# A change to a kernel

A Trainium2 kernel in raw Bass. Each change is traced through the code before it is run; then its result is given, and at the end why.

## The inputs

The reference program's inputs, by name, type and shape:

~~~text
L0_attn_x: float32 [4, 1024, 512]
L0_attn_conv_w: float32 [512, 1, 4]
L0_attn_conv_b: float32 [512]
L0_attn_xproj_w: float32 [160, 512]
L0_attn_dtproj_w: float32 [512, 128]
L0_attn_dtproj_b: float32 [512]
L0_attn_A_log: float32 [512, 16]
L0_attn_D_skip: float32 [512]
L0_ffn_Wg1: float32 [8, 512]
L0_ffn_Wg2: float32 [8, 8]
L0_ffn_Wup: float32 [8, 256, 512]
L0_ffn_bup: float32 [8, 256]
L0_ffn_Wdown: float32 [8, 512, 256]
L0_ffn_bdown: float32 [8, 512]
L0_c: float32 [4, 512]
L0_wmod: float32 [512, 3072]
~~~

## The kernel

This version passes the check below. Parts that the changes do not touch are left out, as marked.

~~~python
import concourse.bass as bass
from concourse import mybir
from contextlib import ExitStack
from collections import Counter
T, D, NS, NC = 4096, 512, 16, 8
CT, FT = 512, 256
NE, NM = 8, 16
NF = 2 * NC
W = 4 * NS
NDA, NDB, NG = 2, 4, 3
NH, NWD = 3, 3
LAG = 6
F0 = 24
EMPTIED = {"rows": ("mod", "mod"), "gbrows": ("gbcp", "gb0"), "tr": ("hm", "hm"),
           "bcp": ("bct", "bct"), "ct": ("ctm", "ctm"), "dtp": ("dtt", "dtt"), "dz": ("m", "m"),
           "ftr": ("fev", "fev"), "r1": ("r12", "tg"), "r2": ("r22", "lg"), "r5": ("r52", "stt"),
           "flip": ("acc", "acc")}
ATTENTION = {
    "ldx": -5, "sta": (7, 9, 11, 13), "nma": 15, "stb": (17, 19, 21, 23), "rsa": 25, "pad": 19, "xn": (27, 29, 29, 31), "tr": (31, 35, 39, 43),
    "hm": (33, 37, 41, 45), "u3": (35, 39, 43, 47), "hc": 47, "ldxp": 47, "lddt": 65, "bcp": 61, "bcq": (63, 67, 69),
    "bct": 71, "bw": 73, "ct": 73, "ctm": 75, "dtp": 71, "dtq": (75, 77, 79), "dtt": 81, "ug": (83, 85, 87, 89),
    "dz": (89, 93, 97, 101), "ab": (91, 95, 99, 103), "m": (91, 95, 99, 103), "ex": (93, 97, 101, 105), "ln": 107,
    "del": (109, 113, 117, 121), "du": (111, 115, 119, 123), "ud": (113, 117, 121, 125)}
TAPS = [(37, 0, 2, None), (41, 0, 1, None), (45, 1, 2, None), (47, 0, 0, 45), (49, 2, 2, None), (51, 1, 1, 49),
        (53, 3, 2, None), (55, 2, 1, 53), (57, 1, 0, None), (59, 3, 1, 57), (61, 2, 0, None), (63, 3, 0, 61)]
ROUTER = {
# ... lines 27 to 35 left out
PAIR = {"sr": -4, "wd": -4, "up": (0, 2), "th": (4, 4), "ys": (4, 4), "t1": (6, 6), "g": (8, 10), "dn": (12, 14),
        "to": (16, 16), "fin": (18, 18), "out": (20, 20), "gbl": 18, "xa": 22}
FAST = {"sr": -4, "wd": -4, "up": (0, 2), "th": (4, 4), "ys": (4, 4), "t1": (4, 4), "g": (6, 8), "dn": (10, 10),
        "to": (16, 16), "fin": (18, 18), "out": (20, 20), "gbl": 18, "xa": 22}
PAIRS = [49 + 8 * p for p in range(16)]
FAST_PAIRS = [49 + 6 * p for p in range(16)]
TAIL_PAIRS = [49 + 8 * p for p in range(16)]
FIRST = ((7, ("gbclamp",)), (17, ("rows", 4)), (19, ("mod", 4)), (21, ("rows", 3)), (23, ("mod", 3)), (25, ("late",)),
         (41, ("xa", 1, 0)), (41, ("xa", 1, 1)), (43, ("xa", 2, 1)), (45, ("gbl", 0)))
SKIP0 = ((2, 6), (3, 8), (0, 14), (1, 18))
SKIP = ((2, 0), (3, 6), (0, 14), (1, 18))
def attention_places(c):
    at = []
    for what, places in ATTENTION.items():
        if what == "ldx" and c < 2:
# ... lines 51 to 60 left out
def router_places(cs):
    at = []
    for what, places in ROUTER["even" if cs % 2 == 0 else "last" if cs // 2 == NC - 2 else "odd"].items():
        if isinstance(places, tuple):
            at += [(h, (what, cs, i)) for i, h in enumerate(places)]
        else:
            at.append((places, (what, cs)))
    return at
# ... lines 69 to 72 left out
    at = [(b + pair["sr"], ("sr", cs, p)), (b + pair["wd"], ("wd", cs, p))]
    for what in ("up", "th", "ys", "t1", "g"):
# ... lines 75 to 78 left out
        for what in ("to", "fin", "out"):
# ... lines 80 to 85 left out
def head():
# ... lines 87 to 89 left out
    a += [("hc", 0), ("ldxp", 0), ("ldb",), ("rows", 2)] + [("conv", 0, dt, tap) for _, dt, tap, _ in TAPS]
    a += [("lddt", 0), ("mod", 2), ("bcp", 0), ("dtp", 0)]
    a += [(what, 0, kk) for kk in (1, 2, 3) for what in ("bcq", "dtq")]
    a += [("bct", 0), ("dtt", 0), ("bw", 0), ("br", 0, 0), ("br", 0, 1), ("ct", 0), ("ctm", 0)]
    for dt in range(4):
        a += [("dz", 0, dt), ("ab", 0, dt), ("m", 0, dt), ("ex", 0, dt)]
    a += [("gbrows",), ("gbcp",), ("ldx", 1), ("wu", 0), ("wu", 1), ("ldc",), ("ln", 0)]
    a += [("del", 0, 0), ("du", 0, 0), ("da", 0, 0, 0), ("dbu", 0, 0, 0), ("del", 0, 1), ("du", 0, 1), ("dbu", 0, 0, 1)]
    return a
def schedule():
    places = {}
    def place(h, task):
        places.setdefault(h, []).append(task)
    for dt in range(4):
        if dt > 1:
            place(1, ("del", 0, dt))
            place(1, ("du", 0, dt))
        place(3 + 2 * (dt // 2), ("ud", 0, dt))
    for h, task in FIRST:
        place(h, task)
    for i in range(8):
        place(8 * i + 9, ("whi", i))
        place(8 * i + 11, ("wlo", i, 0))
        place(8 * i + 13, ("wlo", i, 1))
        if i > 1:
            place(8 * i - 3, ("wu", i))
    for c in range(1, NC):
        for h, task in attention_places(c):
            place(2 * W * (c - 1) + h, task)
    for cs in range(NF):
        for h, task in router_places(cs):
            place(2 * W * (cs // 2 + 1) + h, task)
    for cs in range(NF):
        for p in range(NE):
            for h, task in ffn_places(cs, p):
                place(2 * W * (cs // 2 + 1) + h, task)
    for c in range(0, NC, 2):
        for n in range(NS):
            place(2 * W * c + 8 * n + 11, ("st", c, n))
    turns, sums = {}, {}
    for i in range(W * NC):
        c, n, j = i // W, i // 4 % NS, i % 4
        turns.setdefault(i + LAG, []).append(("flip", c, n, j))
    for c in range(NC):
        for j, h in SKIP if c else SKIP0:
            turns.setdefault(W * c + h // 2, []).append(("flip", c, -1, j))
    for s, flips in turns.items():
        sums[s + 1] = [("acc", *k) for _, *k in flips]
    def unit(i):
        return i // W, i // 4 % NS, i % 4
    order = head()
    for s in range(max(places) // 2 + 1):
        if s < W * NC:
            order.append(("scan", *unit(s)))
        order += turns.get(s, [])
        if s + 1 < W * NC:
            order.append(("da", *unit(s + 1)))
        if s + 2 < W * NC:
            order.append(("dbu", *unit(s + 2)))
        if s % 4 == 1 and s // 4 + 2 < NS * NC:
            order.append(("br", *divmod(s // 4 + 2, NS)))
        order += places.get(2 * s, [])
        order += sums.get(s, [])
        order += places.get(2 * s + 1, [])
    return order
def adaln_kernel(nc, x, pvec, alog, ct, wmod, xpT, dtT, wg1T, wg2T, wupT, bup, wdT, bdn, out):
    f32, f32r, u32 = mybir.dt.float32, mybir.dt.float32r, mybir.dt.uint32
    ALU, ACT = mybir.AluOpType, mybir.ActivationFunctionType
    EPS = 1e-5
    ctx = ExitStack()
    with ctx:
        def sb(name, shape, dt=f32):
            return ctx.enter_context(nc.sbuf_tensor(name, shape, dt))
        ACC = sb("ACC", [128, 10, D])
        U = sb("U", [128, 4, CT])
        DELP = sb("DELP", [128, 2, 4, CT + 3])
        DEL = DELP[:, :, :, 3:CT + 3]
        DU = sb("DU", [128, 2, 4, CT])
        BR = sb("BR", [128, 2, CT])
        DB = sb("DB", [128, NDB, CT])
        H = sb("H", [128, NH, 4, CT])
        G = sb("G", [128, NG, FT])
        TY = sb("TY", [128, 4 * FT])
        XT = sb("XT", [128, 4 * D])
        XH = XT[:, 0:4 * FT]
        TO = XT[:, 4 * FT:4 * D].rearrange("p (j d) -> p j d", j=2)
        TH = TY[:, 0:2 * FT].rearrange("p (s t) -> p s t", s=2)
        YS = TY[:, 2 * FT:4 * FT].rearrange("p (s t) -> p s t", s=2)
        SR = sb("SR", [128, 2, FT])
        H2H = sb("H2H", [128, 2, 4, FT], f32r)
        H2L = sb("H2L", [128, 2, 4, FT], f32r)
        WUH = sb("WUH", [128, 4, 2048], f32r)
        WUL = sb("WUL", [128, 4, 2048], f32r)
        WD = sb("WD", [128, NWD, 2, D])
        GB = sb("GB", [128, D])
        PV = sb("PV", [128, 4, 7])
        BUP = sb("BUP", [128, NM])
        BUPH = sb("BUPH", [128, NM])
        AN = sb("AN", [128, 4, NS])
        MOD = sb("MOD", [128, 5, 4, 4])
        DGA = sb("DGA", [128, 4, 4])
        WG1 = sb("WG1", [128, 4, NE])
        WG2 = sb("WG2", [NE, NE])
        BDN = sb("BDN", [NE, D])
        ID = sb("ID", [128, 128])
        ONE = sb("ONE", [128, 1])
        MH = sb("MH", [128, 4])
        IO = sb("IO", [128, NE])
        CTM = sb("CTM", [128, 2, 4, NS])
        ST = sb("ST", [128, NS, 4])
        HC = sb("HC", [128, 4, 3])
        ABS, AMV, ARS, ANM = [sb(f"NA{i}", [128, 4, k]) for i, k in enumerate((6, 2, 1, 1))]
        ASM, ANG, ASQ = [sb(f"NB{i}", [128, 4]) for i in range(3)]
        FSM, FNG, FSQ = [sb(f"NG{i}", [128, 2]) for i in range(3)]
        FRS, FNM = [sb(f"NF{i}", [128, 2, 1]) for i in range(2)]
        JUNK = sb("JUNK", [128, 4, D])
        LG = sb("LG", [128, 2, NE])
        MX = sb("MX", [128, 2, NE])
        IX = sb("IX", [128, 2, NE], u32)
        IXF = sb("IXF", [128, 2, NE])
        RS = sb("RS", [128, 4, 2])
        DM, PE1, P1, P2 = [RS[:, i] for i in range(4)]
        S1 = sb("S1", [128, 2, NE])
        S2 = sb("S2", [128, 2, NE])
        STT = sb("STT", [NE, FT])
        XN2 = XH.rearrange("p (j d) -> p j d", j=2)
        H2F = XH.rearrange("p (j d t) -> p d j t", j=2, d=4)
        HHV, HLV = [[z[:, h].rearrange("p d (j t) -> p d j t", j=2) for h in range(2)] for z in (H2H, H2L)]
        WS = [XH, TY[:]]
        banks = [ctx.enter_context(nc.psum_tensor(f"pb{i}", [128, 512], f32)) for i in range(8)]
        DA, DN = banks[0:2], banks[6:8]
        bscr = nc.dram_tensor("bscr", [NC, NS, CT], f32).ap()
        sscr = nc.dram_tensor("sscr", [2 * NC, NE, FT], f32).ap()
        gscr = nc.dram_tensor("gscr", [4, D], f32).ap()
        x_v = x.rearrange("(c j p) d -> c p j d", p=128, j=4)
        wm_v = wmod.rearrange("(k p) (g n) -> g p k n", p=128, g=6)
        wu_v = wupT.rearrange("(k p) (h n) -> k h p n", p=128, h=2)
        wd_v = wdT.rearrange("(e k p) o -> e p k o", p=128, k=2)
        CTX = H[:, 1, 3, 0:16].rearrange("p (k b) -> p k b", k=4)
        SC = ST[:, 12:16]
        MT1, MT2 = H[:, 1, 3, 32:48], H[:, 1, 3, 48:64]
        WD0 = WD[:, 0:2].rearrange("p r k d -> p (r k) d")
        WM = [WD0, H[:, 2], XT[:].rearrange("p (k d) -> p k d", k=4), WD0, DEL[:, 1], DU[:, 1]]
# ... lines 233 to 235 left out
        nth, tally = {}, Counter()
# ... lines 237 to 239 left out
        at = {task: i for i, task in enumerate(order)}
        bank_of, freed = {}, {}
# ... lines 242 to 248 left out
                last[b] = at[held[b]]
        S = {}
        for name in ("id0", "id", "one", "mh", "io", "sc0", "sc", "an0", "an", "buph", "modp", "mod",
                     "clamp", "dga", "gbp", "gb0", "gbclamp", "whi", "wlo", "bs", "mv", "rs", "xn", "pad", "tr", "hm",
                     "u3", "hc", "conv", "cvs", "cva", "bcp", "bct", "ct", "ctm", "dtp", "dtt", "dz", "ab", "m", "ex", "ln", "del",
                     "du", "ud", "ug", "da", "dbu", "scan", "st", "flip", "acc", "asm", "ang", "asq", "fsm", "fng", "fsq", "frs", "fxn", "ftr", "fev",
                     "hh", "hl", "g1", "tg", "g2", "lg", "rt", "sel", "e1", "r5", "stt", "up", "th", "ys", "t1", "g", "bm",
                     "dn0", "dn1", "to", "fin",
                     "d_ctx", "d_x", "d_pv", "d_alog", "d_wm0", "d_wm1", "d_wm2", "d_wm3", "d_wm4", "d_wm5", "d_wg1",
                     "d_wg2", "d_bup", "d_bdn", "d_xa0", "d_xa1", "d_xp", "d_dtp", "d_bw", "d_br0", "d_br1", "d_gs",
                     "d_gb", "d_wu0", "d_wu1", "d_wd0", "d_wd1", "d_wd2", "d_sw", "d_sr0", "d_sr1", "d_o0",
                     "d_o1", "d_o2", "d_o3"):
            S[name] = ctx.enter_context(nc.semaphore(f"s_{name}"))
        def work_bank(eng, task):
            past = freed[task]
            if past is not None:
                sem = next(sem for done, sem in EMPTIED.values() if done == past[0])
                eng.wait_ge(S[sem], nth[past] * (2 if sem == "fev" else 1))
            return banks[bank_of[task]]
        def tap_done(eng, c, dt, tap):
            sem = "conv" if ("conv", c, dt, tap) in nth else "cva"
            eng.wait_ge(S[sem], nth[sem, c, dt, tap])
        def up_of(m):
            return banks[5][:, m % 2 * FT:m % 2 * FT + FT]
        def acc_tile(c, j):
            return ACC[:, 2 * (c % 2) + j] if j < 2 else ACC[:, 4 + 2 * (c % 3) + j - 2]
        def shift(g, dt, c):
            return MOD[:, g, dt, c // 2:c // 2 + 1]
        def par(dt, k):
            return PV[:, dt, k:k + 1]
        def xn_of(c):
            return DU[:, c % 2]
        def hm_of(c):
            return DELP[:, c % 2]
        def xp_of(c):
            return xn_of(c)[:, 0:2].rearrange("p k t -> p (k t)")[:, 0:640].rearrange("p (k e) -> p k e", k=4)
        def bct_of(c):
            return xn_of(c)[0:32, 2]
        def dtt_of(c):
            return xn_of(c)[:, 3]
        def slot(c, n, q):
            return (c * NS + n) * 4 + q
        block = ctx.enter_context(nc.Block())
        @block.sync
        def _(eng):
            for task in order:
# ... lines 295 to 307 left out
                elif what == "ldc":
                    eng.dma_start(WM[4], wm_v[4]).then_inc(S["d_wm4"], 16)
                    eng.wait_ge(S["modp"], nth["rows", 0])
                    eng.dma_start(WM[3], wm_v[3]).then_inc(S["d_wm3"], 16)
                    eng.dma_start(WG1[:], wg1T.rearrange("(k p) e -> p k e", p=128)).then_inc(S["d_wg1"], 16)
                    eng.dma_start(WG2[:], wg2T).then_inc(S["d_wg2"], 16)
                    eng.dma_start(BUP[:], bup).then_inc(S["d_bup"], 16)
                    eng.dma_start(BDN[:], bdn).then_inc(S["d_bdn"], 16)
                elif what == "ldx":
                    c = k[0]
                    if c == 1:
                        eng.wait_ge(S["gbp"], 1)
                    else:
                        eng.wait_ge(S["dbu"], slot(c - 2, NS - 1, 3) + 1)
# ... lines 322 to 363 left out
                elif what == "wu":
# ... lines 365 to 368 left out
                    elif i == 0:
                        eng.wait_ge(S["modp"], nth["rows", 2])
                    eng.dma_start(WS[h], wu_v[kk, h]).then_inc(S[f"d_wu{h}"], 16)
                elif what == "wd":
                    cs, e = k
                    i = cs * NE + e
                    if i >= NWD:
                        eng.wait_ge(S["dn1"], 2 * (i - NWD) + 2)
                    elif i == 0:
                        eng.wait_ge(S["modp"], nth["rows", 3])
                    eng.dma_start(WD[:, i % NWD], wd_v[e]).then_inc(S[f"d_wd{i % NWD}"], 16)
                elif what == "sw":
                    eng.wait_ge(S["stt"], k[0] + 1)
                    eng.dma_start(sscr[k[0]], STT[:]).then_inc(S["d_sw"], 16)
                elif what == "sr":
                    cs, e = k
                    if e == 0:
                        eng.wait_ge(S["d_sw"], 16 * (cs + 1))
                    if e >= 2:
                        eng.wait_ge(S["ys"], cs * NM + 2 * (e - 2) + 2)
                    elif cs:
                        eng.wait_ge(S["ys"], (cs - 1) * NM + 2 * e + 14)
                    eng.dma_start(SR[:, e % 2], sscr[cs, e:e + 1, :].to_broadcast([128, FT])).then_inc(
                        S[f"d_sr{e % 2}"], 16)
                elif what == "out":
# ... lines 394 to 400 left out
            eng.wait_ge(S["d_bw"], 16 * NC)
            eng.wait_ge(S["d_sw"], 16 * NF)
        @block.gpsimd
        def _(eng):
            for task in order:
                what, *k = task
                if what == "begin":
                    eng.memset(ID[:], 0.0).then_inc(S["id0"], 1)
                    eng.wait_ge(S["id0"], 1)
                    eng.affine_select(out=ID[:], in_=ID[:], compare_op=ALU.not_equal, fill=1.0, base=0,
                                      pattern=[[-1, 128]], channel_multiplier=1).then_inc(S["id"], 1)
                    eng.memset(ONE[:], 1.0).then_inc(S["one"], 1)
                    eng.memset(MH[:], -0.5).then_inc(S["mh"], 1)
                    eng.iota(IO[:], pattern=[[1, NE]], base=0, channel_multiplier=0,
                             allow_small_or_imprecise_dtypes=True).then_inc(S["io"], 1)
                elif what == "rsa":
                    c = k[0]
                    if c:
                        eng.wait_ge(S["asq"], 4 * c)
                        eng.tensor_scalar(ARS[:, :, 0], ASQ[:], 1.0 / D, EPS, ALU.mult, ALU.add).then_inc(S["rs"], 1)
                        eng.wait_ge(S["rs"], 3 * c + 2)
# ... lines 422 to 428 left out
                    eng.wait_ge(S["rs"], 4 * c + 1)
                    eng.tensor_tensor(ARS[:, :, 0], ARS[:, :, 0], MH[:], ALU.pow).then_inc(S["rs"], 1)
                    eng.wait_ge(S["rs"], 4 * c + 2)
                    eng.tensor_tensor(ANM[:, :, 0], AMV[:, :, 0], ARS[:, :, 0], ALU.mult).then_inc(S["rs"], 1)
                    eng.wait_ge(S["rs"], 4 * c + 3)
                    eng.tensor_scalar(ANM[:, :, 0], ANM[:, :, 0], -1.0, 1.0, ALU.mult, ALU.mult).then_inc(S["rs"], 1)
                elif what == "nma":
                    eng.wait_ge(S["asm"], 4 * k[0])
                    eng.tensor_scalar(ANG[:], ASM[:], -1.0 / D, 1.0, ALU.mult, ALU.mult).then_inc(S["ang"], 1)
                elif what == "nmf":
                    eng.wait_ge(S["fsm"], 2 * (k[0] + 1))
                    eng.tensor_scalar(FNG[:], FSM[:], -1.0 / D, 1.0, ALU.mult, ALU.mult).then_inc(S["fng"], 1)
                elif what == "pad":
                    c = k[0]
                    if c == 1:
                        eng.wait_ge(S["modp"], nth["rows", 4])
                    if c >= 2:
                        eng.wait_ge(S["da"], slot(c - 2, NS - 1, 3) + 1)
# ... lines 447 to 462 left out
                elif what == "del" and k[0]:
                    c, dt = k
                    eng.wait_ge(S["m"], nth["m", c, dt])
                    eng.wait_ge(S["ln"], 4 * c + dt + 1)
                    eng.tensor_tensor(DEL[:, c % 2, dt], DEL[:, c % 2, dt], xn_of(c)[:, dt], ALU.add).then_inc(
                        S["del"], 1)
# ... lines 469 to 473 left out
                elif what == "hl":
                    cs, i = k
                    d = slice(2 * i, 2 * i + 2)
                    if cs >= 2:
                        eng.wait_ge(S["up"], (cs - 1) * NM)
                    eng.wait_ge(S["hh"], cs + 1)
                    eng.tensor_tensor(HLV[cs % 2][:, d], H2F[:, d], HHV[cs % 2][:, d].bitcast(f32),
                                      ALU.subtract).then_inc(S["hl"], 1)
                elif what == "wlo":
                    i, half = k
                    kk, h = divmod(i, 2)
                    sl = slice(h * 1024 + half * 512, h * 1024 + half * 512 + 512)
                    eng.wait_ge(S["whi"], i + 1)
                    eng.tensor_tensor(WUL[:, kk, sl], WS[h][:, half * 512:half * 512 + 512], WUH[:, kk, sl].bitcast(f32),
                                      ALU.subtract).then_inc(S["wlo"], 1)
                elif what == "sel1":
                    cs = k[0]
                    if cs == 0:
                        eng.wait_ge(S["io"], 1)
                    eng.wait_ge(S["rt"], 9 * cs + 8)
                    for j in range(2):
                        eng.tensor_scalar(S1[:, j], IO[:], IXF[:, j, 0:1], P1[:, j:j + 1], ALU.is_equal,
                                          ALU.mult).then_inc(S["sel"], 1)
                elif what == "sel2":
                    cs = k[0]
                    eng.wait_ge(S["rt"], 9 * cs + 9)
                    for j in range(2):
                        eng.tensor_scalar(S2[:, j], IO[:], IXF[:, j, 1:2], P2[:, j:j + 1], ALU.is_equal,
                                          ALU.mult).then_inc(S["sel"], 1)
                    eng.wait_ge(S["sel"], 5 * cs + 4)
                    eng.tensor_tensor(S1[:], S1[:], S2[:], ALU.add).then_inc(S["sel"], 1)
                elif what == "dbu":
                    c, n, q = k
                    i = slot(c, n, q)
                    if n == 0:
                        eng.wait_ge(S["du"], nth["du", c, q])
                    if q == 0:
                        eng.wait_ge(S[f"d_br{n % 2}"], 16 * ((c * NS + n) // 2 + 1))
# ... lines 512 to 522 left out
                elif what == "g":
                    cs, m = k
                    i = cs * NM + m
                    eng.wait_ge(S["ys"], i + 1)
                    eng.wait_ge(S["t1"], i + 1)
                    if i >= NG:
                        eng.wait_ge(S["dn1"], i - NG + 1)
# ... lines 530 to 533 left out
                    eng.wait_ge(S["to"], nth["to", cs, j])
                    eng.tensor_tensor(acc, acc, TO[:, j], ALU.add).then_inc(S["fin"], 1)
        @block.scalar
        def _(eng):
            squares = []
            def square_out(eng, sem):
                if len(squares) >= 4:
                    old = squares[-4]
                    eng.wait_ge(S[old], squares[:-3].count(old))
                squares.append(sem)
                return JUNK[:, (len(squares) - 1) % 4]
            for task in order:
                what, *k = task
                if what == "begin":
                    eng.wait_ge(S["d_ctx"], 16)
                    eng.activation(SC, CTX, ACT.Tanh, scale=0.5).then_inc(S["sc0"], 1)
                elif what == "decay":
                    eng.wait_ge(S["d_alog"], 16)
                    eng.activation(AN[:], AN[:], ACT.Exp).then_inc(S["an0"], 1)
                elif what == "gbcp":
                    eng.wait_ge(S["gbp"], 1)
                    eng.activation(GR0, banks[bank_of["gbrows",]][0:4, :], ACT.Copy).then_inc(S["gb0"], 1)
                elif what == "sta" and k[0]:
                    c, j = k
                    if j == 0:
                        eng.wait_ge(S["d_x"], 16 * (c + 1))
                    eng.activation(xn_of(c)[:, j], xn_of(c)[:, j], ACT.Copy, accum_out=ASM[:, j:j + 1]).then_inc(S["asm"], 1)
                elif what == "stb":
                    c, j = k
# ... lines 563 to 565 left out
                elif what == "fst":
                    cs, j = k
                    c, jj = cs // 2, 2 * (cs % 2) + j
                    eng.wait_ge(S["acc"], nth["acc", c, NS - 1, jj])
                    eng.activation(acc_tile(c, jj), acc_tile(c, jj), ACT.Copy, accum_out=FSM[:, j:j + 1]).then_inc(
                        S["fsm"], 1)
                elif what == "fsu":
# ... lines 573 to 673 left out
                elif what == "st":
                    c, n = k
                    if c == 0 and n == 12:
                        eng.wait_ge(S["modp"], 5)
                    eng.wait_ge(S["scan"], slot(c, n, 3) + 1)
                    eng.activation(ST[:, n], H[:, (c * NS + n) % NH, :, CT - 1], ACT.Copy).then_inc(S["st"], 1)
                elif what == "whi":
                    i = k[0]
                    kk, h = divmod(i, 2)
                    eng.wait_ge(S[f"d_wu{h}"], 16 * (i // 2 + 1))
                    eng.activation(WUH[:, kk, h * 1024:h * 1024 + 1024], WS[h], ACT.Copy).then_inc(S["whi"], 1)
                elif what == "fxn":
                    cs, j = k
                    if j == 0:
                        if cs == 0:
                            eng.wait_ge(S["wlo"], 16)
                        else:
                            eng.wait_ge(S["hl"], 2 * cs)
                            eng.wait_ge(S["g1"], cs)
                        eng.wait_ge(S["frs"], 3 * (cs + 1))
                    eng.activation(XN2[:, j], acc_tile(cs // 2, 2 * (cs % 2) + j), ACT.Identity, scale=FRS[:, j],
                                   bias=FNM[:, j]).then_inc(S["fxn"], 1)
                elif what == "fev":
# ... lines 697 to 699 left out
                        eng.wait_ge(S["mod"], max(nth["mod", 4], nth["mod", 3]))
                    eng.wait_ge(S["ftr"], nth["ftr", cs, h])
                    for dt in (2 * h, 2 * h + 1):
                        half = banks[bank_of["ftr", cs, h]][:, dt % 2 * FT:(dt % 2 + 1) * FT]
                        eng.activation(H2F[:, dt], half.rearrange("p (j t) -> p j t", j=2), ACT.Identity,
                                       scale=shift(4, dt, c), bias=shift(3, dt, c)).then_inc(S["fev"], 1)
                elif what == "hh":
                    cs = k[0]
                    if cs >= 2:
                        eng.wait_ge(S["up"], (cs - 1) * NM)
                    eng.wait_ge(S["fev"], 4 * (cs + 1))
                    eng.activation(HHV[cs % 2], H2F, ACT.Copy).then_inc(S["hh"], 1)
                elif what == "r12":
                    cs = k[0]
                    if cs:
                        eng.wait_ge(S["d_sw"], 16 * cs)
                        eng.wait_ge(S["bm"], 2 * cs)
                    eng.wait_ge(S["g1"], cs + 1)
                    eng.activation(STT[:], banks[bank_of["r1", cs]][0:NE, 0:FT], ACT.Tanh).then_inc(S["tg"], 1)
                elif what == "e1":
                    cs = k[0]
                    eng.wait_ge(S["rt"], 9 * cs + 3)
                    eng.activation(PE1, DM, ACT.Exp).then_inc(S["e1"], 1)
                elif what == "r52":
                    cs = k[0]
                    eng.wait_ge(S["r5"], cs + 1)
                    eng.activation(STT[:], banks[bank_of["r5", cs]][0:NE, 0:FT], ACT.Copy).then_inc(S["stt"], 1)
                elif what == "th":
                    cs, m = k
                    i = cs * NM + m
                    if i == 0:
                        eng.wait_ge(S["buph"], 1)
                        eng.wait_ge(S["wlo"], 16)
                    if i >= 2:
                        eng.wait_ge(S["g"], i - 1)
                    eng.wait_ge(S["up"], i // 2 * 2 + 2)
                    eng.activation(TH[:, m % 2], up_of(m), ACT.Tanh, scale=0.5,
                                   bias=BUPH[:, m:m + 1]).then_inc(S["th"], 1)
                elif what == "t1":
                    cs, m = k
                    eng.wait_ge(S["th"], cs * NM + m + 1)
                    eng.activation(TH[:, m % 2], TH[:, m % 2], ACT.Copy, scale=0.5, bias=0.5).then_inc(S["t1"], 1)
        @block.vector
        def _(eng):
            def clamp(src, dst, tmp, sem, n0):
                eng.tensor_scalar(tmp, src, 0.0, 2.0, ALU.is_ge, ALU.mult).then_inc(sem, 1)
                eng.wait_ge(sem, n0 + 1)
                eng.tensor_scalar(tmp, tmp, -1.0, None, ALU.add).then_inc(sem, 1)
                eng.wait_ge(sem, n0 + 2)
                eng.tensor_tensor(dst, src, tmp, ALU.mult).then_inc(sem, 1)
                eng.wait_ge(sem, n0 + 3)
                eng.scalar_tensor_tensor(out=dst, in0=dst, scalar=0.25, in1=tmp, op0=ALU.max, op1=ALU.mult).then_inc(
                    sem, 1)
            for task in order:
# ... lines 754 to 766 left out
                elif what == "mod":
                    g = k[0]
                    src = banks[bank_of["rows", g]][:, 0:16]
                    dst = MOD[:, g].rearrange("p d b -> p (d b)")
                    eng.wait_ge(S["modp"], nth["rows", g])
                    if g in (1, 4):
                        eng.tensor_scalar(dst, src, 1.0, None, ALU.add).then_inc(S["mod"], 1)
# ... lines 774 to 777 left out
                        eng.wait_ge(S["clamp"], 4)
                        eng.wait_ge(S["d_pv"], 16)
                        eng.tensor_tensor(DGA[:], MOD[:, 2], PV[:, :, 6:7].to_broadcast([128, 4, 4]),
                                          ALU.mult).then_inc(S["dga"], 1)
                    else:
                        eng.tensor_copy(dst, src).then_inc(S["mod"], 1)
                elif what == "gbclamp":
                    eng.wait_ge(S["gb0"], 1)
                    clamp(GR0, GR0, GR1, S["gbclamp"], 0)
                elif what == "sta" and k[0] == 0:
                    c, j = k
                    if j == 0:
                        eng.wait_ge(S["d_x"], 16)
# ... lines 791 to 859 left out
                elif what == "r31":
                    cs = k[0]
                    eng.wait_ge(S["rt"], 9 * cs + 2)
                    eng.tensor_tensor(DM, MX[:, :, 1], MX[:, :, 0], ALU.subtract).then_inc(S["rt"], 1)
                    for j in range(2):
                        eng.max_index(IX[:, j], MX[:, j], LG[:, j]).then_inc(S["rt"], 1)
                elif what == "r4":
                    cs = k[0]
                    eng.wait_ge(S["rt"], 9 * cs + 5)
                    eng.tensor_copy(IXF[:], IX[:]).then_inc(S["rt"], 1)
                elif what == "r40":
                    cs = k[0]
                    eng.wait_ge(S["e1"], cs + 1)
                    eng.tensor_scalar(P1, PE1, 1.0, None, ALU.add).then_inc(S["rt"], 1)
                elif what == "r41":
                    eng.wait_ge(S["rt"], 9 * k[0] + 7)
                    eng.reciprocal(P1, P1).then_inc(S["rt"], 1)
                elif what == "r42":
                    cs = k[0]
                    eng.wait_ge(S["rt"], 9 * cs + 8)
                    eng.tensor_tensor(P2, PE1, P1, ALU.mult).then_inc(S["rt"], 1)
                elif what == "ys":
                    cs, m = k
                    i = cs * NM + m
                    if m % 2 == 0:
                        eng.wait_ge(S[f"d_sr{m // 2 % 2}"], 16 * (i // 4 + 1))
                    eng.wait_ge(S["th"], i // 2 * 2 + 2)
                    eng.scalar_tensor_tensor(out=YS[:, m % 2], in0=up_of(m),
                                             scalar=BUP[:, m:m + 1], in1=SR[:, m // 2 % 2], op0=ALU.add,
                                             op1=ALU.mult).then_inc(S["ys"], 1)
                elif what == "to":
                    cs, j = k
                    if j == 0:
                        eng.wait_ge(S["d_gb"], 16 * (cs // 4 + 1))
                    if cs:
                        eng.wait_ge(S["fin"], nth["fin", cs - 1, j])
                    eng.wait_ge(S[f"dn{j}"], NM * (cs + 1))
                    eng.tensor_tensor(TO[:, j], DN[j][:], GB[:], ALU.mult).then_inc(S["to"], 1)
        @block.tensor
        def _(eng):
            for task in order:
                what, *k = task
                if what == "rows":
# ... lines 903 to 906 left out
                    for dt in range(4):
                        for kk in range(4):
                            t = eng.matmul(b[:, dt * 4:dt * 4 + 4], WM[g][:, kk, dt * 128:dt * 128 + 128], SC[:, kk, :],
                                           start=kk == 0, stop=kk == 3)
                    t.then_inc(S["modp"], 1)
                elif what == "gbrows":
                    eng.wait_ge(S["d_wm5"], 16)
                    b = work_bank(eng, task)[0:4, :]
                    for kk in range(3):
                        eng.matmul(b, SC[:, kk, :], WM[5][:, kk, :], start=kk == 0, stop=False)
                    eng.matmul(b, SC[:, 3, :], WM[5][:, 3, :], start=False, stop=True).then_inc(S["gbp"], 1)
                elif what == "tr":
                    c, dt = k
# ... lines 920 to 984 left out
                elif what == "r1":
                    cs = k[0]
                    if cs == 0:
                        eng.wait_ge(S["d_wg1"], 16)
                    eng.wait_ge(S["fev"], 4 * (cs + 1))
                    b = work_bank(eng, task)[0:NE, 0:FT].rearrange("e (j t) -> e j t", j=2)
                    for kk in range(4):
                        t = eng.matmul(b, WG1[:, kk], H2F[:, kk], start=kk == 0, stop=kk == 3)
                    t.then_inc(S["g1"], 1)
                elif what == "r2":
                    cs = k[0]
                    if cs == 0:
                        eng.wait_ge(S["d_wg2"], 16)
                    eng.wait_ge(S["tg"], cs + 1)
                    b = work_bank(eng, task)
                    for j in range(2):
                        t = eng.matmul(b[:, j * 8:j * 8 + 8], STT[:, j * 128:j * 128 + 128], WG2[:], start=True,
                                       stop=True)
                    t.then_inc(S["g2"], 1)
                elif what == "r5":
                    cs = k[0]
                    eng.wait_ge(S["sel"], 5 * (cs + 1))
                    b = work_bank(eng, task)
                    for j in range(2):
                        t = eng.transpose(b[0:NE, j * 128:j * 128 + 128], S1[:, j], ID[:])
                    t.then_inc(S["r5"], 1)
                elif what == "up":
                    cs, m = k
                    if m == 0:
                        eng.wait_ge(S["hl"], 2 * (cs + 1))
                        if cs == 0:
                            eng.wait_ge(S["wlo"], 16)
                    if m % 2 == 0 and cs + m:
                        eng.wait_ge(S["ys"], cs * NM + m)
                    b = up_of(m)
                    sl = slice(m * 128, m * 128 + 128)
                    for kk in range(4):
                        eng.matmul(b, WUH[:, kk, sl], H2H[:, cs % 2, kk], start=kk == 0, stop=False)
                        eng.matmul(b, WUH[:, kk, sl], H2L[:, cs % 2, kk], start=False, stop=False)
                        t = eng.matmul(b, WUL[:, kk, sl], H2H[:, cs % 2, kk], start=False, stop=kk == 3)
                    t.then_inc(S["up"], 1)
                elif what == "dn":
                    cs, m, j = k
                    if m == 0:
                        if cs == 0 and j == 0:
                            eng.wait_ge(S["d_bdn"], 16)
                        if j == 0:
                            eng.wait_ge(S["stt"], cs + 1)
                        if cs:
                            eng.wait_ge(S["to"], nth["to", cs - 1, j])
                        eng.matmul(DN[j][:], STT[:, j * 128:j * 128 + 128], BDN[:], start=True, stop=False).then_inc(
                            S["bm"], 1)
                    if j == 0:
                        if m % 2 == 0:
                            eng.wait_ge(S[f"d_wd{(cs * NE + m // 2) % NWD}"], 16 * ((cs * NE + m // 2) // NWD + 1))
                        eng.wait_ge(S["g"], cs * NM + m + 1)
                    eng.matmul(DN[j][:], G[:, (cs * NM + m) % NG, j * 128:j * 128 + 128],
                               WD[:, (cs * NE + m // 2) % NWD, m % 2], start=False,
                               stop=m == NM - 1).then_inc(S[f"dn{j}"], 1)
def kernel(L0_attn_x, L0_attn_conv_w, L0_attn_conv_b, L0_attn_xproj_w, L0_attn_dtproj_w, L0_attn_dtproj_b,
# ... lines 1045 to 1049 left out
    def col(a):
        return np.asarray(a).reshape(4, 128, -1).transpose(1, 0, 2)
# ... lines 1052 to 1070 left out
    for name, a in ins.items():
        a = np.ascontiguousarray(a)
        arrays[f"in_{name}"] = a
        args.append(nc.dram_tensor(f"in_{name}", a.shape, mybir.dt.from_np(a.dtype), kind="ExternalInput").ap())
    args.append(nc.dram_tensor("out_0", (T, D), mybir.dt.float32, kind="ExternalOutput").ap())
# ... lines 1076 to 1079 left out
~~~

## The check

Each version is built for the chip and then run in the instruction-level simulator with its race detector on. The run must end, and the outputs must be finite and agree with the reference within bounds. A version can fail by a data race, a semaphore race, a deadlock, NaN or inf, wrong values, a read of memory that it has not written, or a refusal by the build. The simulator fills memory that was never written with NaN and refuses most reads of bytes that still belong to an earlier tile. The race detector takes semaphore waits and drains, with what follows from them, as order. Queue order serves between TensorE's matmuls and transposes, except in the row-tile case below; on another engine it does not order a compute instruction's write after an earlier compute instruction's read, whatever the distance. It also counts as data races, when nothing orders them, two engines on one PSUM bank and 32-partition quadrant, reads included; two matmuls from different row tiles of one tiling mode into one bank and quadrant; and two Pool instructions in which different Q7 cores both read or both write the same 16 partitions, the cores being counted from each operand's start partition. A wait on an engine's compute instruction covers its earlier compute instructions. Most reads of SBUF or PSUM bytes last written under another tensor's name are refused, padding included.

## Change 1, to the kernel above

~~~diff
--- before.py
+++ after.py
@@ -41,6 +41,7 @@
 FAST_PAIRS = [49 + 6 * p for p in range(16)]
 TAIL_PAIRS = [49 + 8 * p for p in range(16)]
 FIRST = ((7, ("gbclamp",)), (17, ("rows", 4)), (19, ("mod", 4)), (21, ("rows", 3)), (23, ("mod", 3)), (25, ("late",)),
+         (27, ("bdh",)), (29, ("bdl",)),
          (41, ("xa", 1, 0)), (41, ("xa", 1, 1)), (43, ("xa", 2, 1)), (45, ("gbl", 0)))
 SKIP0 = ((2, 6), (3, 8), (0, 14), (1, 18))
 SKIP = ((2, 0), (3, 6), (0, 14), (1, 18))
@@ -93,7 +94,7 @@
     a += [("bct", 0), ("dtt", 0), ("bw", 0), ("br", 0, 0), ("br", 0, 1), ("ct", 0), ("ctm", 0)]
     for dt in range(4):
         a += [("dz", 0, dt), ("ab", 0, dt), ("m", 0, dt), ("ex", 0, dt)]
-    a += [("gbrows",), ("gbcp",), ("ldx", 1), ("wu", 0), ("wu", 1), ("ldc",), ("ln", 0)]
+    a += [("gbrows",), ("gbcp",), ("ldx", 1), ("wu", 0), ("wu", 1), ("bdz",), ("ldc",), ("ln", 0)]
     a += [("del", 0, 0), ("du", 0, 0), ("da", 0, 0, 0), ("dbu", 0, 0, 0), ("del", 0, 1), ("du", 0, 1), ("dbu", 0, 0, 1)]
     return a
 def schedule():
@@ -190,11 +191,11 @@
         DGA = sb("DGA", [128, 4, 4])
         WG1 = sb("WG1", [128, 4, NE])
         WG2 = sb("WG2", [NE, NE])
-        BDN = sb("BDN", [NE, D])
+        BDN = sb("BDN", [96, D], f32r)
         ID = sb("ID", [128, 128])
         ONE = sb("ONE", [128, 1])
         MH = sb("MH", [128, 4])
-        IO = sb("IO", [128, NE])
+        IO = sb("IO", [128, 104])
         CTM = sb("CTM", [128, 2, 4, NS])
         ST = sb("ST", [128, NS, 4])
         HC = sb("HC", [128, 4, 3])
@@ -202,20 +203,23 @@
         ASM, ANG, ASQ = [sb(f"NB{i}", [128, 4]) for i in range(3)]
         FSM, FNG, FSQ = [sb(f"NG{i}", [128, 2]) for i in range(3)]
         FRS, FNM = [sb(f"NF{i}", [128, 2, 1]) for i in range(2)]
-        JUNK = sb("JUNK", [128, 4, D])
+        JUNK = sb("JUNK", [128, 3, D])
         LG = sb("LG", [128, 2, NE])
         MX = sb("MX", [128, 2, NE])
         IX = sb("IX", [128, 2, NE], u32)
         IXF = sb("IXF", [128, 2, NE])
         RS = sb("RS", [128, 4, 2])
         DM, PE1, P1, P2 = [RS[:, i] for i in range(4)]
-        S1 = sb("S1", [128, 2, NE])
-        S2 = sb("S2", [128, 2, NE])
-        STT = sb("STT", [NE, FT])
+        S1 = sb("S1", [128, 2, 104])
+        S2 = sb("S2", [128, 2, 104])
+        SHI = sb("SHI", [128, 2, NE], f32r)
+        STT = sb("STT", [104, FT])
+        STR = sb("STR", [96, FT], f32r)
         XN2 = XH.rearrange("p (j d) -> p j d", j=2)
         H2F = XH.rearrange("p (j d t) -> p d j t", j=2, d=4)
         HHV, HLV = [[z[:, h].rearrange("p d (j t) -> p d j t", j=2) for h in range(2)] for z in (H2H, H2L)]
         WS = [XH, TY[:]]
+        TG, SCT, BDX = STT[0:NE], STT[96:96 + NE], XT[0:96, 4 * FT:4 * FT + D]
         banks = [ctx.enter_context(nc.psum_tensor(f"pb{i}", [128, 512], f32)) for i in range(8)]
         DA, DN = banks[0:2], banks[6:8]
         bscr = nc.dram_tensor("bscr", [NC, NS, CT], f32).ap()
@@ -252,7 +256,7 @@
                      "clamp", "dga", "gbp", "gb0", "gbclamp", "whi", "wlo", "bs", "mv", "rs", "xn", "pad", "tr", "hm",
                      "u3", "hc", "conv", "cvs", "cva", "bcp", "bct", "ct", "ctm", "dtp", "dtt", "dz", "ab", "m", "ex", "ln", "del",
                      "du", "ud", "ug", "da", "dbu", "scan", "st", "flip", "acc", "asm", "ang", "asq", "fsm", "fng", "fsq", "frs", "fxn", "ftr", "fev",
-                     "hh", "hl", "g1", "tg", "g2", "lg", "rt", "sel", "e1", "r5", "stt", "up", "th", "ys", "t1", "g", "bm",
+                     "hh", "hl", "g1", "tg", "g2", "lg", "rt", "sel", "bdz", "bdh", "bdl", "e1", "r5", "stt", "up", "th", "ys", "t1", "g", "bm",
                      "dn0", "dn1", "to", "fin",
                      "d_ctx", "d_x", "d_pv", "d_alog", "d_wm0", "d_wm1", "d_wm2", "d_wm3", "d_wm4", "d_wm5", "d_wg1",
                      "d_wg2", "d_bup", "d_bdn", "d_xa0", "d_xa1", "d_xp", "d_dtp", "d_bw", "d_br0", "d_br1", "d_gs",
@@ -263,7 +267,7 @@
             past = freed[task]
             if past is not None:
                 sem = next(sem for done, sem in EMPTIED.values() if done == past[0])
-                eng.wait_ge(S[sem], nth[past] * (2 if sem == "fev" else 1))
+                eng.wait_ge(S[sem], nth[past] * (2 if sem in ("fev", "stt") else 1))
             return banks[bank_of[task]]
         def tap_done(eng, c, dt, tap):
             sem = "conv" if ("conv", c, dt, tap) in nth else "cva"
@@ -312,7 +316,9 @@
                     eng.dma_start(WG1[:], wg1T.rearrange("(k p) e -> p k e", p=128)).then_inc(S["d_wg1"], 16)
                     eng.dma_start(WG2[:], wg2T).then_inc(S["d_wg2"], 16)
                     eng.dma_start(BUP[:], bup).then_inc(S["d_bup"], 16)
-                    eng.dma_start(BDN[:], bdn).then_inc(S["d_bdn"], 16)
+                    eng.wait_ge(S["bdz"], 1)
+                    for r in (0, 32, 64):
+                        eng.dma_start(BDX[r:r + NE], bdn).then_inc(S["d_bdn"], 16)
                 elif what == "ldx":
                     c = k[0]
                     if c == 1:
@@ -378,8 +384,8 @@
                         eng.wait_ge(S["modp"], nth["rows", 3])
                     eng.dma_start(WD[:, i % NWD], wd_v[e]).then_inc(S[f"d_wd{i % NWD}"], 16)
                 elif what == "sw":
-                    eng.wait_ge(S["stt"], k[0] + 1)
-                    eng.dma_start(sscr[k[0]], STT[:]).then_inc(S["d_sw"], 16)
+                    eng.wait_ge(S["stt"], 2 * k[0] + 1)
+                    eng.dma_start(sscr[k[0]], SCT).then_inc(S["d_sw"], 16)
                 elif what == "sr":
                     cs, e = k
                     if e == 0:
@@ -411,8 +417,11 @@
                                       pattern=[[-1, 128]], channel_multiplier=1).then_inc(S["id"], 1)
                     eng.memset(ONE[:], 1.0).then_inc(S["one"], 1)
                     eng.memset(MH[:], -0.5).then_inc(S["mh"], 1)
-                    eng.iota(IO[:], pattern=[[1, NE]], base=0, channel_multiplier=0,
-                             allow_small_or_imprecise_dtypes=True).then_inc(S["io"], 1)
+                    eng.memset(IO[:], -1.0).then_inc(S["io"], 1)
+                    eng.wait_ge(S["io"], 1)
+                    for g in range(4):
+                        eng.iota(IO[:, 32 * g:32 * g + NE], pattern=[[1, NE]], base=0, channel_multiplier=0,
+                                 allow_small_or_imprecise_dtypes=True).then_inc(S["io"], 1)
                 elif what == "rsa":
                     c = k[0]
                     if c:
@@ -432,6 +441,9 @@
                     eng.tensor_tensor(ANM[:, :, 0], AMV[:, :, 0], ARS[:, :, 0], ALU.mult).then_inc(S["rs"], 1)
                     eng.wait_ge(S["rs"], 4 * c + 3)
                     eng.tensor_scalar(ANM[:, :, 0], ANM[:, :, 0], -1.0, 1.0, ALU.mult, ALU.mult).then_inc(S["rs"], 1)
+                elif what == "bdz":
+                    eng.wait_ge(S["modp"], nth["rows", 2])
+                    eng.memset(BDX, 0.0).then_inc(S["bdz"], 1)
                 elif what == "nma":
                     eng.wait_ge(S["asm"], 4 * k[0])
                     eng.tensor_scalar(ANG[:], ASM[:], -1.0 / D, 1.0, ALU.mult, ALU.mult).then_inc(S["ang"], 1)
@@ -489,7 +501,9 @@
                 elif what == "sel1":
                     cs = k[0]
                     if cs == 0:
-                        eng.wait_ge(S["io"], 1)
+                        eng.wait_ge(S["io"], 5)
+                    else:
+                        eng.wait_ge(S["r5"], cs)
                     eng.wait_ge(S["rt"], 9 * cs + 8)
                     for j in range(2):
                         eng.tensor_scalar(S1[:, j], IO[:], IXF[:, j, 0:1], P1[:, j:j + 1], ALU.is_equal,
@@ -500,8 +514,13 @@
                     for j in range(2):
                         eng.tensor_scalar(S2[:, j], IO[:], IXF[:, j, 1:2], P2[:, j:j + 1], ALU.is_equal,
                                           ALU.mult).then_inc(S["sel"], 1)
-                    eng.wait_ge(S["sel"], 5 * cs + 4)
+                    eng.wait_ge(S["sel"], 7 * cs + 4)
                     eng.tensor_tensor(S1[:], S1[:], S2[:], ALU.add).then_inc(S["sel"], 1)
+                    eng.wait_ge(S["sel"], 7 * cs + 5)
+                    eng.tensor_copy(SHI[:], S1[:, :, 0:NE]).then_inc(S["sel"], 1)
+                    eng.wait_ge(S["sel"], 7 * cs + 6)
+                    eng.tensor_tensor(S1[:, :, 32:32 + NE], S1[:, :, 0:NE], SHI[:].bitcast(f32), ALU.subtract).then_inc(
+                        S["sel"], 1)
                 elif what == "dbu":
                     c, n, q = k
                     i = slot(c, n, q)
@@ -537,11 +556,11 @@
         def _(eng):
             squares = []
             def square_out(eng, sem):
-                if len(squares) >= 4:
-                    old = squares[-4]
-                    eng.wait_ge(S[old], squares[:-3].count(old))
+                if len(squares) >= 3:
+                    old = squares[-3]
+                    eng.wait_ge(S[old], squares[:-2].count(old))
                 squares.append(sem)
-                return JUNK[:, (len(squares) - 1) % 4]
+                return JUNK[:, (len(squares) - 1) % 3]
             for task in order:
                 what, *k = task
                 if what == "begin":
@@ -703,6 +722,10 @@
                         half = banks[bank_of["ftr", cs, h]][:, dt % 2 * FT:(dt % 2 + 1) * FT]
                         eng.activation(H2F[:, dt], half.rearrange("p (j t) -> p j t", j=2), ACT.Identity,
                                        scale=shift(4, dt, c), bias=shift(3, dt, c)).then_inc(S["fev"], 1)
+                elif what == "bdh":
+                    eng.wait_ge(S["d_bdn"], 48)
+                    eng.activation(BDN[0:64], BDX[0:64], ACT.Copy).then_inc(S["bdh"], 1)
+                    eng.activation(BDN[64:96], BDX[64:96], ACT.Copy).then_inc(S["bdh"], 1)
                 elif what == "hh":
                     cs = k[0]
                     if cs >= 2:
@@ -712,10 +735,9 @@
                 elif what == "r12":
                     cs = k[0]
                     if cs:
-                        eng.wait_ge(S["d_sw"], 16 * cs)
-                        eng.wait_ge(S["bm"], 2 * cs)
+                        eng.wait_ge(S["g2"], cs)
                     eng.wait_ge(S["g1"], cs + 1)
-                    eng.activation(STT[:], banks[bank_of["r1", cs]][0:NE, 0:FT], ACT.Tanh).then_inc(S["tg"], 1)
+                    eng.activation(TG, banks[bank_of["r1", cs]][0:NE, 0:FT], ACT.Tanh).then_inc(S["tg"], 1)
                 elif what == "e1":
                     cs = k[0]
                     eng.wait_ge(S["rt"], 9 * cs + 3)
@@ -723,7 +745,11 @@
                 elif what == "r52":
                     cs = k[0]
                     eng.wait_ge(S["r5"], cs + 1)
-                    eng.activation(STT[:], banks[bank_of["r5", cs]][0:NE, 0:FT], ACT.Copy).then_inc(S["stt"], 1)
+                    if cs:
+                        eng.wait_ge(S["d_sw"], 16 * cs)
+                        eng.wait_ge(S["bm"], 2 * cs)
+                    eng.activation(SCT, banks[bank_of["r5", cs]][96:104, 0:FT], ACT.Copy).then_inc(S["stt"], 1)
+                    eng.activation(STR[:], banks[bank_of["r5", cs]][0:96, 0:FT], ACT.Copy).then_inc(S["stt"], 1)
                 elif what == "th":
                     cs, m = k
                     i = cs * NM + m
@@ -781,6 +807,10 @@
                                           ALU.mult).then_inc(S["dga"], 1)
                     else:
                         eng.tensor_copy(dst, src).then_inc(S["mod"], 1)
+                elif what == "bdl":
+                    eng.wait_ge(S["bdh"], 2)
+                    eng.tensor_tensor(BDN[64:96], BDX[64:96], BDN[64:96].bitcast(f32), ALU.subtract).then_inc(
+                        S["bdl"], 1)
                 elif what == "gbclamp":
                     eng.wait_ge(S["gb0"], 1)
                     clamp(GR0, GR0, GR1, S["gbclamp"], 0)
@@ -891,6 +921,7 @@
                     cs, j = k
                     if j == 0:
                         eng.wait_ge(S["d_gb"], 16 * (cs // 4 + 1))
+                        eng.wait_ge(S["bdl"], 1)
                     if cs:
                         eng.wait_ge(S["fin"], nth["fin", cs - 1, j])
                     eng.wait_ge(S[f"dn{j}"], NM * (cs + 1))
@@ -998,15 +1029,15 @@
                     eng.wait_ge(S["tg"], cs + 1)
                     b = work_bank(eng, task)
                     for j in range(2):
-                        t = eng.matmul(b[:, j * 8:j * 8 + 8], STT[:, j * 128:j * 128 + 128], WG2[:], start=True,
+                        t = eng.matmul(b[:, j * 8:j * 8 + 8], TG[:, j * 128:j * 128 + 128], WG2[:], start=True,
                                        stop=True)
                     t.then_inc(S["g2"], 1)
                 elif what == "r5":
                     cs = k[0]
-                    eng.wait_ge(S["sel"], 5 * (cs + 1))
+                    eng.wait_ge(S["sel"], 7 * (cs + 1))
                     b = work_bank(eng, task)
                     for j in range(2):
-                        t = eng.transpose(b[0:NE, j * 128:j * 128 + 128], S1[:, j], ID[:])
+                        t = eng.transpose(b[0:104, j * 128:j * 128 + 128], S1[:, j], ID[:])
                     t.then_inc(S["r5"], 1)
                 elif what == "up":
                     cs, m = k
@@ -1027,12 +1058,12 @@
                     cs, m, j = k
                     if m == 0:
                         if cs == 0 and j == 0:
-                            eng.wait_ge(S["d_bdn"], 16)
+                            eng.wait_ge(S["bdl"], 1)
                         if j == 0:
-                            eng.wait_ge(S["stt"], cs + 1)
+                            eng.wait_ge(S["stt"], 2 * (cs + 1))
                         if cs:
                             eng.wait_ge(S["to"], nth["to", cs - 1, j])
-                        eng.matmul(DN[j][:], STT[:, j * 128:j * 128 + 128], BDN[:], start=True, stop=False).then_inc(
+                        eng.matmul(DN[j][:], STR[:, j * 128:j * 128 + 128], BDN[:], start=True, stop=False).then_inc(
                             S["bm"], 1)
                     if j == 0:
                         if m % 2 == 0:
~~~

### Trace

1. Hunks in order.
- FIRST gains `bdh` at 27 and `bdl` at 29; head gains `bdz` before `ldc`.
- BDN becomes [96, 512] f32r and IO becomes 104 wide. JUNK goes from 4 to 3 slots, and S1/S2 become 104 wide. SHI and STR are new, STT is [104, 256], and the views TG, SCT and BDX are added.
- Semaphores bdz, bdh and bdl are added, and `work_bank` doubles the stt count.
- `ldc` waits for bdz and sends bdn three times into BDX. `sw` waits for 2k+1 and sends SCT.
- Pool: IO memset plus four iotas, a `bdz` memset, an r5 wait in `sel1`, and two more instructions in `sel2`.
- Scalar: the JUNK ring of 3, `bdh`, other waits in `r12`, and two copies in `r52`.
- Vector: `bdl`, and a bdl wait in `to`.
- Tensor: `r2` reads TG, `r5` transposes 104 columns, and `dn` uses STR and BDN with K=96.

2. Space, in bytes per partition. The large tensors ACC to GB are 20480+8192+16480+16384+4096+8192+24576+3072+4096+8192+2048+8192+8192+32768+32768+12288+2048 = 212064. From PV to MH, with BDN at 2048 and ID at 512, the sum reaches 215684. The old IO, CTM, ST, HC and statistics give 216780; JUNK 8192 gives 224972, and the remainder with STT 1024 gives 226412. The passing kernel therefore already uses the 16 KiB that the Trainium skill (SBUF) lists as descriptor scratch, so 208 KiB is not the bound here. Change: IO +384, JUNK -2048, S1/S2 +1536, SHI +64, STR +1024, in all +960, to 227372. Active size is 229376, leaving 2004. Rounding the small tensors to 32 bytes costs about 300. It fits; a fourth JUNK slot would have gone over.

3. IO. `memset(IO[:], -1.0)`, then `wait_ge(S["io"], 1)`, then iotas at columns 0, 32, 64 and 96, each 8 wide; the last ends at 104. The count is 5 and `sel1` waits for 5. Gap columns hold -1, which never equals an index, so `is_equal` times P1 gives 0 there.

4. Selection counts. sel1 adds 2; sel2 adds 2, then the add, the copy and the subtract: 7. For cs=0 the add waits for 4, the copy for 5, the subtract for 6, and `r5` for 7. For cs=15: 109, 110, 111, 112. Does S1 get overwritten under a transpose? `wait_ge(S["r5"], cs)` covers the previous one. SHI at cs is written after sel >= 7cs+5, beyond the prior subtract at 7cs. S2 is written after sel1's r5 wait, and that r5 followed sel 7cs. All Pool operands start at partition 0, so each core keeps its own partitions.

5. Values. S1 columns 0:8 hold S, 32:40 hold S minus its f32r value, 64:72 and 96:104 hold S. After the transpose, STR rows 0:8 are hi, 32:40 lo, 64:72 hi again by the f32r write. BDN rows 0:8 and 32:40 are the rounded bias, and 64:72 becomes bias minus rounded. The sum is hi·hi + lo·hi + hi·lo. Gap rows are 0 times 0, both written. SCT keeps full S for the DMA.

6. BDX. It is XT[0:96, 1024:1536], inside WM[2] and TO[:, 0]. Does the memset run under the WM[2] matmuls? `wait_ge(S["modp"], nth["rows", 2])` closes that, with ("rows", 2) earlier in head. The `wu` staging takes XT columns 0:1024, disjoint. The DMAs follow bdz, and each names eight different rows. `bdh` waits for 48, the full count of all three. `bdl` waits for bdh 2, and works in place with all operands starting at 64. `to` waits for bdl 1, so neither the scalar read nor the DMA meets the TO write; j=1 follows on the same queue and uses other columns. The first dn waits for bdl, which implies all of BDN. The views GR0 and GR1 are defined in left-out lines, so their place cannot be checked against BDX.

7. Deadlock around bdz. Sync stops in `ldc` until Pool reaches `bdz`, the task directly before it. Every printed wait of Pool before that names work earlier in the order, and nothing printed needs the later sync DMAs. `bdh` at place 27 follows `ldc`. No cycle.

8. STT split. `r12` at cs writes rows 0:8, whose sole reader is r2; `wait_ge(S["g2"], cs)` covers r2 of cs-1. `r52` waits r5, then d_sw 16cs and bm 2cs, so SCT and STR are free. `sw` waits for 2k+1, the first copy; `dn` waits for 2(cs+1), the second. The bank's next holder waits for nth·2, both copies. At cs=0 these are 1, 2 and 2.

9. Removed waits. r12 used to wait for bm 2cs and d_sw. Which other orders hung on that? IXF, P1 and P2 are rewritten by vector for cs while Pool may still read them for cs-1; the old chain ran r12, bm 2cs, stt, r5, sel. The direct link is gone. The tensor queue replaces it: in the old kernel r2(cs) waited for tg(cs), which needed bm 2cs, so dn(cs-1, 0) and r5(cs-1) had to stand before r2(cs) in the queue, otherwise the passing kernel would hang. The places are unchanged. r5(cs-1) still waits for `sel` 7cs, and a wait on g2(cs+1) covers it. The rt chain hangs on lg and g2: the softmax steps wait for rt, and r22 evacuates r2's bank. The exact r22 lines are left out. The reuse is ordered. By the same places, sel1's r5 wait and r52's bm wait point backward and cannot hang.

10. JUNK ring. With three earlier squares, `squares[-3]` is index len-3, the slot about to be reused, and `squares[:-2].count(old)` includes it. Correct for a ring of 3.

11. Legality. Scalar reads PSUM 96:104 and writes SBUF 96:104. The copy of 0:96 starts at 0; BDX[64:96] starts at 64 with 32 rows. The transpose outputs 104 partitions by 256 fp32 columns, 1 KiB of a bank. Both j are non-accumulating, so clearing bits does no harm. The bias matmul has both operands f32r, K=96 from partition 0 and N=512, one bank. It starts the DN group and fp32 matmuls add to it; accumulation is fp32, and no row tile off zero arises. f32r outputs from Pool and scalar already occur for H2L and WUH. Vector's f32r write in bdl is the only new producer; the Trainium skill does not say anything against it.

12. r5 now touches all four quadrants of its bank. The previous holder is finished through `work_bank`, so no reader remains in quadrants 1 to 3, and the next holder waits for both copies.

13. Weighing. No fault found on printed lines. Riskiest new access: the BDX memset and DMAs over XT, closed by the modp wait before and `wait_ge(S["bdl"], 1)` in `to`; the unseen GR0/GR1 placement is the residual doubt, followed by the space total. The forecast is a pass.

Verdict before the run: it passes the check (chance of passing: 82 in 100).

### Result

The version passed the check. It also gave the right result on a Trainium2 chip.

## Why change 1 passed

A near version failed with a data race:

~~~text
RaceCondition: Serialization hazard (Pool instruction with Q7 core 4 reading SBUF partitions 64-79 then Pool instruction with Q7 core 0 reading SBUF partitions 64-79): the earlier instruction is Pool instruction #48 and engine Pool is only synchronized with Pool instructions through #44 when the current instruction issues; two Q7 cores both reading, or both writing, the same 16 SBUF partitions at the same time can corrupt data and hang the Pool engine (seen on trn2 hardware). Make the Pool engine wait for the earlier instruction's completion before it issues the current one.
Earlier instruction:
[cut]
~~~

From that version to this one:

~~~diff
--- before.py
+++ after.py
@@ -445,8 +445,4 @@
                     eng.wait_ge(S["modp"], nth["rows", 2])
                     eng.memset(BDX, 0.0).then_inc(S["bdz"], 1)
-                elif what == "bdl":
-                    eng.wait_ge(S["bdh"], 2)
-                    eng.tensor_tensor(BDN[64:96], BDX[64:96], BDN[64:96].bitcast(f32), ALU.subtract).then_inc(
-                        S["bdl"], 1)
                 elif what == "nma":
                     eng.wait_ge(S["asm"], 4 * k[0])
@@ -812,4 +808,8 @@
                     else:
                         eng.tensor_copy(dst, src).then_inc(S["mod"], 1)
+                elif what == "bdl":
+                    eng.wait_ge(S["bdh"], 2)
+                    eng.tensor_tensor(BDN[64:96], BDX[64:96], BDN[64:96].bitcast(f32), ALU.subtract).then_inc(
+                        S["bdl"], 1)
                 elif what == "gbclamp":
                     eng.wait_ge(S["gb0"], 1)
~~~

The place most easily broken is the correction of the bias rows, `BDN[64:96]`. All operands of `bdl` start at partition 64. In this version it stands under `@block.vector` as `eng.tensor_tensor(BDN[64:96], BDX[64:96], BDN[64:96].bitcast(f32), ALU.subtract)`. The new Pool instructions (`bdz`, the `IO` fills, `sel1`, `sel2`) all start at partition 0.

The near version issued the same instruction from Pool. By the message's rule, the Q7 cores are counted from the operand's start, so core 0 reads partitions 64-79. Core 4 reads those in an ordinary 128-partition instruction. The message reports exactly that pair of cores, with Pool synchronized only through #44 while the earlier instruction is #48. The current one is `bdl`, the only instruction that the diff takes from Pool; its only wait, `eng.wait_ge(S["bdh"], 2)`, names Scalar's copies of `BDX` and not the preceding Pool instruction. Moving it to Vector removes the pairing, and the same wait still orders it after both writes of `BDN`.

The other risks are closed in the code. `bdz` waits for the `WM[2]` matmuls. `to` waits for `bdl` before `TO` overwrites `BDX`. `g2`, `d_sw` and `bm` guard the two parts of `STT` and `STR`.

The trace in hindsight. The forecast was right. Steps 4, 6 and 8 decided it, with the counts 109 to 112 at cs=15, 48 for `d_bdn`, and 2(cs+1) for `stt`. Step 2 recounts to 227372 bytes, 2004 below 229376. Step 4 noted that the selection operands on Pool start at partition 0, but step 6 saw `bdl` start at 64 without asking what its engine changes, which is the risk the near run shows. The result settles the doubt over `GR0` and `GR1`, the space total and the f32r write on Vector. Steps 6, 7 and 9 leaned on left-out lines for `GR0`, the earlier waits and r22.

To carry over. When an added instruction works on partitions that start above 0, check which engine issues it. On Pool the Q7 cores are counted from that start, so it needs a wait on the preceding Pool instructions, or an explicit drain, where a different core of theirs and one of its own both read, or both write, the same 16 partitions.
